# A change to a kernel

A Trainium2 kernel in raw Bass. Each change is traced through the code before it is run; then its result is given, and at the end why.

## The inputs

The reference program's inputs, by name, type and shape:

~~~text
L0_attn_hidden_states: float32 [8, 512, 512]
L0_attn_w_q: float32 [512, 512]
L0_attn_w_kv: float32 [64, 512]
L0_attn_w_proj: float32 [512, 512]
L0_attn_b_proj: float32 [512]
L0_ffn_gate_w: float32 [32, 512]
L0_ffn_gate_bias: float32 [32]
L0_ffn_fc1_w: float32 [256, 512]
L0_ffn_fc2_w: float32 [512, 256]
L0_ffn_w1: float32 [32, 256, 256]
L0_ffn_w2: float32 [32, 256, 256]
L0_ffn_shared_up_w: float32 [1024, 512]
L0_ffn_shared_down_w: float32 [512, 1024]
~~~

## The kernel

This version passes the check below. Parts that the changes do not touch are left out, as marked.

~~~python
import numpy as np
import concourse.bass as bass
from concourse import mybir
from contextlib import ExitStack
F32 = mybir.dt.float32
F32R = mybir.dt.float32r
U32 = mybir.dt.uint32
I32 = mybir.dt.int32
ALU = mybir.AluOpType
ACT = mybir.ActivationFunctionType
AX = mybir.AxisListType
P = 128
B, S, D = 8, 512, 512
T = B * S
TB = S // P
G = T // P
KC = D // P
NH, HD = 16, 32
LAT, INTER, E = 256, 256, 32
# ... lines 20 to 25 left out
FG = LAT + E
# ... lines 27 to 32 left out
BASE = 16
# ... lines 34 to 39 left out
def at(i, per, n):
    return i * per + (BASE + n)
# ... lines 42 to 59 left out
def front(nc, x, consts, fc1g, xnt_hi, xnt_lo, rows, cst, logits):
    with ExitStack() as ctx:
# ... lines 62 to 65 left out
        R = 2
# ... lines 67 to 78 left out
        half = sb("f_half", [P, TB])
        tmp = sb("f_tmp", [P, TB])
        rstd = sb("f_rstd", [P, TB])
        pt = [ctx.enter_context(nc.psum_tensor(f"f_pt{c}", [P, S], F32)) for c in range(KC)]
        pf = [ctx.enter_context(nc.psum_tensor(f"f_pf{i}", [P, S], F32)) for i in range(TB)]
# ... lines 84 to 101 left out
        def first(i):
            return isinstance(i, int) and i == 0
        @block.sync
        def _(sp):
            for s_ in xnt_saved:
                sp.sem_inc(s_, 16 * BASE)
# ... lines 108 to 118 left out
            for u in range(R):
                sp.wait_ge(xnt_saved[u], stored(B // R - 1, u))
                sp.wait_ge(xl_saved[u], xl_stored(B // R - 1, u))
        @block.scalar
        def _(act):
            for s_ in (hi_made, half_made, xl_made):
                act.sem_inc(s_, BASE)
            for s_ in xl_saved:
                act.sem_inc(s_, 16 * BASE)
# ... lines 128 to 132 left out
            def root(i, u):
                act.wait_ge(veps_made, after(i, u, 1, 1))
                nc.scalar.activation(half[:, :], veps[:, :], ACT.Sqrt, scale=0.25).then_inc(half_made, 1)
# ... lines 136 to 142 left out
            def latent(i, u):
# ... lines 144 to 150 left out
                act.dma_start(rows[bass.ds(i * R * S + u * S, S), 0:LAT].rearrange("(i p) l -> p i l", p=P),
                              xl[u % R][:, :, 0:LAT]).then_inc(xl_saved[u % R], 16)
            pipeline(act, ((0, root), (1, high), (2, latent)), B // R, R)
            act.wait_ge(cst_in, 16)
        @block.tensor
        def _(pe):
            pe.sem_inc(xnt_done, BASE)
            pe.sem_inc(fc_done, BASE)
            pe.wait_ge(ident_in, 16)
            def turn(i, u):
                pe.wait_ge(lo_made, after(i, u, KC, 0))
                for t in range(TB):
                    pe.wait_ge(xn_made, after(i, u, TB, t + 1))
                    for c in range(KC):
                        mm = pe.transpose(pt[c][:, t * P:(t + 1) * P], xn[:, t, c * P:(c + 1) * P], ident)
                    mm.then_inc(xnt_done, 1)
            def multiply(i, u):
                if first(i) and u == 0:
                    pe.wait_ge(wlo_made, 1)
                pe.wait_ge(lo_made, after(i, u, KC, KC))
                for t in range(TB):
                    pe.wait_ge(xl_made, after(i, u - 1, TB, t + 1))
                    for c in range(KC):
                        tok = slice(t * P, (t + 1) * P)
                        mm = three(pe, pf[t][:, 0:FG], (hi[u % R][:, c, tok], lo[u % R][:, c, tok]),
                                   (whi[:, c, :], wlo[:, c, :]), c == 0, c == KC - 1)
                    mm.then_inc(fc_done, 1)
            pipeline(pe, ((1, turn), (2, multiply)), B // R, R)
        @block.vector
        def _(dve):
            for s_ in (veps_made, xn_made, lo_made, lg_made, chain):
                dve.sem_inc(s_, BASE)
            NC = 3 * TB
            def statistics(i, u):
# ... lines 185 to 193 left out
                nc.vector.tensor_scalar(veps[:, :], mv[:, :, 1], EPS, None, ALU.add).then_inc(veps_made, 1)
            def normalise(i, u):
                dve.wait_ge(half_made, after(i, u, 1, 1))
                dve.wait_ge(veps_made, after(i, u, 1, 1))
                nc.vector.reciprocal(tmp[:, :], half[:, :]).then_inc(chain, 1)
# ... lines 199 to 201 left out
                nc.vector.scalar_tensor_tensor(out=tmp[:, :], in0=tmp[:, :], scalar=0.25, in1=half[:, :],
                                               op0=ALU.mult, op1=ALU.add).then_inc(chain, 1)
# ... lines 204 to 210 left out
            def low(i, u):
                dve.wait_ge(fc_done, after(i, u - R, TB, TB))
                if not first(i):
# ... lines 214 to 218 left out
            def copy_logits(i, u):
                for t in range(TB):
                    dve.wait_ge(xl_made, after(i, u, TB, t + 1))
                    nc.vector.tensor_copy(logits[:, bass.ds(i * R * TB + (u * TB + t), 1), :],
# ... lines 223 to 225 left out
            pipeline(dve, ((0, statistics), (1, low), (0, normalise), (2, copy_logits)), B // R, R)
def routing(nc, xnt_hi, xnt_lo, xh, xlo, bias, cst, logits, rows, slots_sb, pads_sb, empty, xs, experts_dram, halves, proj_in_sb, wproj):
    with ExitStack() as ctx:
# ... lines 229 to 232 left out
        R, W = 4, 2048
# ... lines 234 to 257 left out
        before = [sb(f"r_before{i}", [P, G, E]) for i in range(2)]
# ... lines 259 to 267 left out
        pt = [ctx.enter_context(nc.psum_tensor(f"r_pt{c}", [P, S], F32)) for c in range(4)]
# ... lines 269 to 277 left out
        def _(sp):
# ... lines 279 to 285 left out
            sp.dma_start(proj_in_sb, wproj).then_inc(proj_in, 16)
            for halves_of in (xnt_hi, xnt_lo):
                sp.dma_start(halves_of[B], halves_of[0]).then_inc(copied, 16)
# ... lines 289 to 299 left out
        def _(pool):
# ... lines 301 to 304 left out
            pool.dma_start(xs[FULL_TILES * P:SLOTS, :].rearrange("(a p) r -> p a r", p=P),
                           empty[:, :].unsqueeze(1).broadcast_to([P, E, ROW])).then_inc(tail_sent, 16)
            nc.gpsimd.tensor_copy(tagged[:, :, E:E + 1].bitcast(U32), cst[:, COL["token"]].unsqueeze(2)).then_inc(named, 1)
# ... lines 308 to 321 left out
        def _(pe):
            pe.wait_ge(picked_made, 1)
            pe.wait_ge(rounded, 2)
            for h in range(2):
                half_g = slice(h * G // 2, (h + 1) * G // 2)
# ... lines 327 to 329 left out
        def _(dve):
# ... lines 331 to 342 left out
            link(nc.vector.tensor_scalar(score[:, :, :], score[:, :, :], 1.0, None, ALU.add))
            link(nc.vector.reciprocal(score[:, :, :], score[:, :, :]))
            link(nc.vector.tensor_tensor(biased[:, :, :], score[:, :, :],
                                         bia[:, :].unsqueeze(1).broadcast_to([P, G, E]), ALU.add))
            link(nc.vector.tensor_reduce(per_group(first_g), grouped(biased), AX.X, ALU.max))
            link(nc.vector.tensor_tensor(grouped(equal), grouped(biased),
                                         per_group(first_g).unsqueeze(2).broadcast_to([P, G * NG, GE]), ALU.is_equal))
            link(nc.vector.scalar_tensor_tensor(out=grouped(other), in0=grouped(equal), scalar=-BIG, in1=grouped(biased),
                                                op0=ALU.mult, op1=ALU.add))
            link(nc.vector.tensor_reduce(per_group(second_g), grouped(other), AX.X, ALU.max))
            link(nc.vector.tensor_reduce(per_group(twice_g), grouped(equal), AX.X, ALU.add))
            link(nc.vector.tensor_scalar(per_group(twice_g), per_group(twice_g), 2.0, None, ALU.is_lt))
            link(nc.vector.scalar_tensor_tensor(out=per_group(twice_g), in0=per_group(twice_g), scalar=-BIG,
                                                in1=per_group(first_g), op0=ALU.mult, op1=ALU.add))
            link(nc.vector.tensor_tensor(per_group(second_g), per_group(second_g), per_group(twice_g), ALU.max))
            link(nc.vector.tensor_tensor(per_group(first_g), per_group(first_g), per_group(second_g), ALU.add))
            mine = first_g[:, :, :].unsqueeze(3).broadcast_to([P, G, NG, NG])
            theirs = first_g[:, :, :].unsqueeze(2).broadcast_to([P, G, NG, NG])
            earlier = (cst[:, COL["earlier"]].rearrange("p (a b) -> p a b", a=NG).unsqueeze(1)
                       .broadcast_to([P, G, NG, NG]))
# ... lines 363 to 365 left out
            link(nc.vector.tensor_tensor(beats[:, :, :, :], beats[:, :, :, :], ties[:, :, :, :], ALU.add))
            link(nc.vector.tensor_reduce(per_group(twice_g), beats[:, :, :, :].rearrange("p g a b -> p (g a) b"),
                                         AX.X, ALU.add))
            link(nc.vector.tensor_scalar(per_group(twice_g), per_group(twice_g), float(TOPG), -BIG, ALU.is_ge, ALU.mult))
            link(nc.vector.tensor_tensor(grouped(biased), grouped(biased),
                                         per_group(twice_g).unsqueeze(2).broadcast_to([P, G * NG, GE]), ALU.add))
# ... lines 372 to 381 left out
            link(nc.vector.tensor_reduce(token_sum[:, :], score[:, :, :], AX.X, ALU.add))
            link(nc.vector.reciprocal(token_sum[:, :], token_sum[:, :]))
            link(nc.vector.scalar_tensor_tensor(out=tagged[:, :, 0:E], in0=score[:, :, :], scalar=ROUTED_SCALE,
                                                in1=token_sum[:, :].unsqueeze(2).broadcast_to([P, G, E]),
# ... lines 386 to 394 left out
            for k in (1, 2, 4, 8, 16):
                a, z = before[now], before[1 - now]
                link(nc.vector.tensor_copy(z[:, 0:k, :], a[:, 0:k, :]))
                link(nc.vector.tensor_tensor(z[:, k:G, :], a[:, k:G, :], a[:, 0:G - k, :], ALU.add))
                now = 1 - now
            earlier_tiles = before[now]
            link(nc.vector.tensor_tensor(count[:, :], earlier_tiles[:, G - 1, :], pt[3][:, (G // 2 - 1) * E:G // 2 * E], ALU.add))
            link(nc.vector.tensor_scalar(count_i[:, :], count[:, :], float(P - 1), None, ALU.add))
# ... lines 403 to 406 left out
            for k in (1, 2, 4, 8, 16):
                a, z = tiles[now], tiles[1 - now]
                link(nc.vector.tensor_copy(z[:, 0:k], a[:, 0:k]))
                link(nc.vector.tensor_tensor(z[:, k:E], a[:, k:E], a[:, 0:E - k], ALU.add))
# ... lines 411 to 414 left out
            link(nc.vector.tensor_tensor(other[:, :, :], earlier_tiles[:, :, :],
                                         start[:, :].unsqueeze(1).broadcast_to([P, G, E]), ALU.add))
            for h in range(2):
                gs = slice(h * G // 2, (h + 1) * G // 2)
                link(nc.vector.tensor_tensor(other[:, gs, :], other[:, gs, :],
                                             pt[h][:, :].rearrange("p (g e) -> p g e", e=E), ALU.add))
            link(nc.vector.scalar_tensor_tensor(out=other[:, :, :], in0=other[:, :, :], scalar=1.0, in1=picked[:, :, :],
                                                op0=ALU.add, op1=ALU.mult))
# ... lines 423 to 425 left out
            link(nc.vector.tensor_scalar(slots_sb[:, :, :], top8[:, :, :], -1.0, None, ALU.add))
            link(nc.vector.tensor_tensor(pad[0][:, :], start[:, :], count[:, :], ALU.add))
            link(nc.vector.tensor_scalar(pad[0][:, :], pad[0][:, :], cst[:, COL["lane"]], None, ALU.add))
            link(nc.vector.scalar_tensor_tensor(out=pad[1][:, :], in0=end[:, :], scalar=float(P), in1=pad[0][:, :],
                                                op0=ALU.mult, op1=ALU.is_le))
            link(nc.vector.scalar_tensor_tensor(out=pad[0][:, :], in0=pad[1][:, :], scalar=float(2 * SLOTS),
                                                in1=pad[0][:, :], op0=ALU.mult, op1=ALU.add))
            link(nc.vector.tensor_copy(pads_sb[:, :], pad[0][:, :]))
            link(nc.vector.tensor_tensor(owner[:, :, :], end[:, :].unsqueeze(1).broadcast_to([P, 3, E]),
                                         cst[:, COL["tile"]].unsqueeze(2).broadcast_to([P, 3, E]), ALU.is_le))
            link(nc.vector.tensor_reduce(expert_f[:, :], owner[:, :, :], AX.X, ALU.add))
# ... lines 437 to 439 left out
PACE = B * NH * TB // (G // 2)
HC = NH // KC
SHALF = S // 2
ROWS = [3, 2, 1, 0]
SPC = [0, 128, 384, 768]
NSP = 10 * P
PTC = {0: (0, 0), 1: (512, 128), 3: (896, 384), 2: (1024, 256)}
# ... lines 447 to 454 left out
U_ORDER += ["q0", "kv", "vt"]
QK_AT = {"q1": 0, "q2": 1, "q3": 2, "q0": 3, "kv": 4}
# ... lines 457 to 459 left out
def middle(nc, x, bproj, xnt_hi, xnt_lo, xh, xlo, rows, wq, wkv, wproj, wup, wdown, cst, slots_sb, pads_sb, empty, xs, sums, partial):
    with ExitStack() as ctx:
# ... lines 462 to 465 left out
        def pb(name):
            return ctx.enter_context(nc.psum_tensor(name, [P, S], F32))
# ... lines 468 to 473 left out
        kv = sb("m_kv", [P, S])
        q = sb("m_q", [P, S])
        rot = sb("m_rot", [P, S])
        qhi = sb("m_qhi", [P, S], F32R)
        qlo = sb("m_qlo", [P, S], F32R)
        qs = sb("m_qs", [96, 2, HC, S], F32R)
        ks = sb("m_ks", [96, S], F32R)
# ... lines 481 to 486 left out
        ot = sb("m_ot", [P, KC, S])
        relu = sb("m_relu", [P, SHALF])
        sq = sb("m_sq", [P, SHALF])
        sqhi = sb("m_sqhi", [P, 2, SHALF], F32R)
        sqlo = sb("m_sqlo", [P, 2, SHALF], F32R)
        res = sb("m_res", [P, TB, D])
        bp = sb("m_bp", [P, D])
# ... lines 494 to 499 left out
        psY = [pb(f"m_psY{i}") for i in range(2)]
        dve_passed, pool_passed, sp_passed = sem("m_dve_passed"), sem("m_pool_passed"), sem("m_sp_passed")
        u_done, s_done, t_done, pv_done = sem("m_u_done"), sem("m_s_done"), sem("m_t_done"), sem("m_pv_done")
        y_step, y_done = sem("m_y_step"), sem("m_y_done")
# ... lines 504 to 508 left out
        sq_made, sqlo_made, res_made, y_out = sem("m_sq_made"), sem("m_sqlo_made"), sem("m_res_made"), sem("m_y_out")
        xh_in, xlo_in, bp_in, res_in = sem("m_xh_in"), sem("m_xlo_in"), sem("m_bp_in"), sem("m_res_in")
        qs_in = [[sem(f"m_qs_in{u}_{j}") for j in range(HC)] for u in range(2)]
        saved = sem("m_saved")
# ... lines 513 to 520 left out
        def stacked(b, c):
            return b * (2 * NQ) + (16 * BASE + NQ * (c // 2 + c % 2))
# ... lines 523 to 525 left out
        def _(sp):
            def load_tokens(b, h):
                tok = slice(h * SHALF, (h + 1) * SHALF)
                for to, src, landed in ((xh, xnt_hi, xh_in), (xlo, xnt_lo, xlo_in)):
                    sp.dma_start(to[:, :, tok].bitcast(F32),
                                 src[bass.ds(b, 1)].rearrange("a p c s -> (a p) c s")[:, :, tok]).then_inc(landed, 16)
# ... lines 532 to 543 left out
                    move(j, 2, qlo)
            for j in range(HC):
                sp.sem_inc(qs_in[0][j], 16 * BASE - NQ)
                sp.sem_inc(qs_in[1][j], 16 * BASE)
            sp.dma_start(bp[:, :], bproj.partition_broadcast(P)).then_inc(bp_in, 16)
# ... lines 549 to 555 stand in the diff
                sp.wait_ge(u_done, at(b, NU, U_AT["q3"] + 1))
                load_tokens(b + 1, 0)
                stack(b, 3, b)
                sp.wait_ge(u_done, at(b, NU, U_AT["up15"] + 1))
                load_tokens(b + 1, 1)
                stack(b + 1, 0, b)
            for landed, value in (*((a, stacked(B, 0)) for a in qs_in[0]), (xh_in, 32 * B), (xlo_in, 32 * B)):
                sp.wait_ge(landed, value)
        @block.gpsimd
        def _(pool):
            for a in sums:
                pool.dma_start(a[T:T + SPARE, :], empty[:, 0:LAT]).then_inc(zeroed, 16)
            with pool.Fori(0, G // 2) as i:
# ... lines 569 to 571 left out
                def fill(j):
                    pool.indirect_dma_start(out=xs, out_offset=bass.IndirectOffsetOnAxis(ap=pidx[:, j:j + 1], axis=0),
                                            in_=empty[:, :], in_offset=None, bounds_check=SLOTS - 1,
                                            oob_is_err=False).then_inc(pads_sent, 16)
                for a in sums:
                    pool.dma_start(a[bass.ds(i * 2 * P, 2 * P), :].rearrange("(g p) l -> p g l", p=P),
                                   empty[:, 0:LAT].unsqueeze(1).broadcast_to([P, 2, LAT])).then_inc(zeroed, 16)
                for u in range(2):
                    pool.dma_start(row[u][:, :], rows[bass.ds(i * 2 * P + u * P, P), :]).then_inc(row_in[u], 16)
                    nc.gpsimd.tensor_copy(idx[u][:, :].unsqueeze(1),
                                          slots_sb[:, bass.ds(i * 2 + u, 1), :]).then_inc(idx_made[u], 1)
                nc.gpsimd.tensor_copy(pidx[:, :], pads_sb[:, bass.ds(i * 2, 2)]).then_inc(pidx_made, 1)
                for u in range(2):
# ... lines 585 to 587 left out
                    for k in range(TOPK):
                        pace(u * TOPK + k)
                        pool.indirect_dma_start(out=xs, out_offset=bass.IndirectOffsetOnAxis(ap=idx[u][:, k:k + 1], axis=0),
# ... lines 591 to 600 left out
        def _(act):
            for s_ in (exp_done, relu_made, sqhi_made, ta_out, tb_out, o_out):
                act.sem_inc(s_, BASE)
            act.sem_inc(qk_copied, BASE - 2)
            act.sem_inc(hi_made, BASE - 2)
            act.sem_inc(saved, 16 * BASE)
            def copy_out(b, name):
                act.wait_ge(u_done, at(b, NU, U_AT[name] + 1))
                if name == "kv":
                    act.wait_ge(v_made, at(b, 1, 0))
                    act.wait_ge(lo_made, at(b, NQK, QK_AT["kv"] + 1 - NQK))
                else:
                    act.wait_ge(lo_made, at(b, NQK, QK_AT[name] if name in ("q2", "q3") else 0 if name == "q1" else QK_AT["q3"] + 1))
                nc.scalar.activation((kv if name == "kv" else q)[:, :], psU[:, :], ACT.Copy).then_inc(qk_copied, 1)
            def high(b, name):
                act.wait_ge(rotated, at(b, NQK, QK_AT[name] + 1))
                if name == "kv":
                    act.wait_ge(s_done, at(b, NH * TB, NH * TB))
                    nc.scalar.activation(ks[:, :], kv[0:96, :], ACT.Copy).then_inc(hi_made, 1)
                else:
                    c = int(name[1:])
                    bb, cc = before(b if c else b + 1, c)
                    for j in range(HC):
                        act.wait_ge(qs_in[cc % 2][j], stacked(bb, cc))
                    nc.scalar.activation(qhi[:, :], q[:, :], ACT.Copy).then_inc(hi_made, 1)
            for name in ("q0", "kv"):
# ... lines 627 to 633 stand in the diff
                    if i == ROWS[0]:
                        act.wait_ge(inv_made, at(b, NH, h - 1))
                    cols = sc[:, h % 2, SPC[i]:SPC[i] + (i + 1) * P]
                    nc.scalar.activation(cols, cols, ACT.Exp, bias=low[:, h % 2, i:i + 1], scale=-1.0,
                                         accum_out=total[:, h % 2, i:i + 1]).then_inc(exp_done, 1)
                def tb(h):
                    act.wait_ge(t_done, at(b, 3 * NH, 3 * h + 2))
                    nc.scalar.activation(pt[:, h % HC, 512:1024], psT[1][:, :], ACT.Copy).then_inc(tb_out, 1)
                def ta(h, c):
                    act.wait_ge(t_done, at(b, 3 * NH, 3 * h + (1 if c == 0 else 3)))
                    if c == 0:
                        act.wait_ge(pv_done, at(b, KC, h // HC))
                        nc.scalar.activation(pt[:, h % HC, 0:512], psT[0][:, :], ACT.Copy).then_inc(ta_out, 1)
                    else:
# ... lines 648 to 654 stand in the diff
                    act.wait_ge(sq_made, at(b, NH, s))
                    act.wait_ge(sqhi_made, at(b, NH, s))
                    nc.scalar.activation(relu[:, :], psU[:, 0:SHALF], ACT.Relu).then_inc(relu_made, 1)
                    act.wait_ge(relu_made, at(b, NH, s + 1))
                    act.wait_ge(y_step, at(b, NH, s - 1))
                    nc.scalar.activation(sqhi[:, s % 2, :], relu[:, :], ACT.Square).then_inc(sqhi_made, 1)
# ... lines 661 to 691 stand in the diff
            dve.sem_inc(rotated, BASE - 2)
            dve.sem_inc(lo_made, BASE - 2)
            dve.sem_inc(v_made, BASE - 1)
            for s_ in (s_out, inv_made, scaled, sq_made, sqlo_made, res_made, y_out):
                dve.sem_inc(s_, BASE)
            def rotate(b, name, parts=(0, 1)):
                n = QK_AT[name]
                x_ = kv[0:96, :] if name == "kv" else q[:, :]
                r_ = rot[0:96, :] if name == "kv" else rot[:, :]
                cos, sin = (a[0:96, :] if name == "kv" else a for a in tables["k" if name == "kv" else "q"])
                if 0 in parts:
# ... lines 703 to 705 left out
                    nc.vector.stream_shuffle(r_, x_, [(i + HD // 2) % HD for i in range(HD)]).then_inc(rot_step, 1)
                    dve.wait_ge(rot_step, at(b, 3 * NQK, 3 * n + 1))
                    nc.vector.tensor_tensor(x_, x_, cos, ALU.mult).then_inc(rot_step, 1)
                if 1 in parts:
                    nc.vector.tensor_tensor(r_, r_, sin, ALU.mult).then_inc(rot_step, 1)
                    dve.wait_ge(rot_step, at(b, 3 * NQK, 3 * n + 3))
                    nc.vector.tensor_tensor(x_, x_, r_, ALU.add).then_inc(rotated, 1)
            def low_part(b, name):
                dve.wait_ge(hi_made, at(b, NQK, QK_AT[name] + 1))
                dve.wait_ge(rotated, at(b, NQK, QK_AT[name] + 1))
                if name == "kv":
                    nc.vector.tensor_tensor(ks[HD:2 * HD, :], kv[HD:2 * HD, :], ks[HD:2 * HD, :].bitcast(F32),
# ... lines 718 to 727 left out
                nc.vector.tensor_copy(vals[:, :, :],
                                      psU[:, :].rearrange("p (t n) -> p t n", n=P)[:, :, 3 * HD:4 * HD]
                                      ).then_inc(v_made, 1)
            for name in ("q0", "kv"):
                rotate(-1, name)
# ... lines 733 to 739 stand in the diff
                    if i == ROWS[0]:
                        dve.wait_ge(t_done, at(b, 3 * NH, 3 * (h - 1)))
                        dve.wait_ge(exp_done, at(b, NH * TB, TB * (h - 1)))
                        dve.wait_ge(scaled, at(b, NH, h - 1))
                    n = (i + 1) * P
                    dve.sem_inc(dve_passed, 1)
                    nc.vector.tensor_tensor_reduce(out=sc[:, h % 2, SPC[i]:SPC[i] + n], in0=psS[k % 2][:, 0:n],
                                                   in1=mask[:, S - n:S], scale=1.0, scalar=3.0e38, op0=ALU.add,
                                                   op1=ALU.min, accum_out=low[:, h % 2, i:i + 1]).then_inc(s_out, 1)
# ... lines 749 to 756 left out
                def shared(s):
                    dve.wait_ge(relu_made, at(b, NH, s + 1))
                    dve.wait_ge(sqlo_made, at(b, NH, s))
                    nc.vector.tensor_tensor(sq[:, :], relu[:, :], relu[:, :], ALU.mult).then_inc(sq_made, 1)
                    dve.wait_ge(sq_made, at(b, NH, s + 1))
                    dve.wait_ge(sqhi_made, at(b, NH, s + 1))
# ... lines 763 to 807 stand in the diff
                pe.sem_inc(s_, BASE)
            pe.sem_inc(u_done, BASE - 3)
            def bank_free(b, name):
                k = U_AT[name]
                last, back = (U_ORDER[k - 1], 0) if k else (U_ORDER[-1], 1)
                if last.startswith("up"):
                    pe.wait_ge(relu_made, at(b, NH, int(last[2:]) + 1))
                elif last == "vt":
                    pe.wait_ge(v_made, at(b, 1, 1 - back))
                else:
# ... lines 818 to 824 stand in the diff
                    mm = three(pe, psU[:, :], (whi[:, c, :], wlo[:, c, :]), (xh[:, c, :], xlo[:, c, :]),
                               c == 0, c == KC - 1)
                mm.then_inc(u_done, 1)
            def queries(b, n):
                cols = slice(n * P, (n + 1) * P)
                project(b, f"q{n}", wq_hi[:, :, cols], wq_lo[:, :, cols])
            def turn_values(b):
                bank_free(b, "vt")
                pe.wait_ge(rotated, at(b, NQK, QK_AT["kv"] + 1))
                for i in range(TB):
                    mm = pe.transpose(psU[:, i * P:(i + 1) * P], kv[:, i * P:(i + 1) * P], ident)
                mm.then_inc(u_done, 1)
# ... lines 837 to 843 stand in the diff
                    bank_free(b, f"up{s}")
                    for c in range(KC):
                        mm = three(pe, psU[:, 0:SHALF], (up_hi[:, c, cols], up_lo[:, c, cols]),
                                   (xh[:, c, tok], xlo[:, c, tok]), c == 0, c == KC - 1)
                    mm.then_inc(u_done, 1)
                def down(s):
                    pe.wait_ge(sqhi_made, at(b, NH, s + 1))
                    pe.wait_ge(sqlo_made, at(b, NH, s + 1))
                    if s % 8 == 0:
                        pe.wait_ge(y_out, at(b, 8, s // 8 * 2))
                    for i in range(2):
                        tok = slice(i * P, (i + 1) * P)
# ... lines 856 to 864 stand in the diff
                    if i == ROWS[0]:
                        pe.wait_ge(qs_in[c % 2][h % HC], stacked(b, c))
                        if h == 0:
                            pe.wait_ge(lo_made, at(b, NQK, 0))
                            pe.wait_ge(hi_made, at(b, NQK, 0))
                    pe.wait_ge(s_out, at(b, NH * TB, k - 1))
                    n = max((i + 1) * P, 2 * P)
                    pe.matmul(psS[k % 2][:, 0:n], qs[:, c % 2, h % HC, i * P:(i + 1) * P], ks[:, 0:n],
                              start=True, stop=True).then_inc(s_done, 1)
                def transposes(h, g):
                    if g == 0:
                        pe.wait_ge(scaled, at(b, NH, h + 1))
                        pe.wait_ge(ta_out, at(b, 2 * NH, 2 * h))
                        todo = [(0, 0, i) for i in range(4)]
                    elif g == 1:
                        pe.wait_ge(tb_out, at(b, NH, h))
                        todo = [(1, 1, i) for i in range(1, 4)] + [(1, 3, 3)]
                    else:
                        pe.wait_ge(ta_out, at(b, 2 * NH, 2 * h + 1))
                        todo = [(0, 2, i) for i in range(2, 4)]
                    for bank, j, i in todo:
                        first, query = PTC[j]
                        to = (first + i * P - query) % 512
                        mm = pe.transpose(psT[bank][:, to:to + P], sc[:, h % 2, SPC[i] + j * P:SPC[i] + (j + 1) * P], ident)
                    mm.then_inc(t_done, 1)
                def values(c, key_tiles):
                    last = HC * c + HC - 1
                    for j in key_tiles:
# ... lines 893 to 900 left out
                            pe.wait_ge(ta_out, at(b, 2 * NH, 2 * last + 2))
                        first, query = PTC[j]
                        for n in range(HC):
                            mm = pe.matmul(psO[n * HD:(n + 1) * HD, query:S], vals[:, j, :], pt[:, n, first:first + S - query],
# ... lines 905 to 948 stand in the diff
def experts(nc, w1, w2, cst, experts_dram, xs, sums):
    with ExitStack() as ctx:
        def sb(name, shape, dt=F32):
            return ctx.enter_context(nc.sbuf_tensor(name, shape, dt))
        def sem(name):
            return ctx.enter_context(nc.semaphore(name))
        def pb(name):
            return ctx.enter_context(nc.psum_tensor(name, [P, S], F32))
# ... lines 957 to 966 left out
        psX, psH, psT, psY = ([pb(f"e_ps{n}{u}") for u in range(2)] for n in "XHTY")
# ... lines 968 to 972 left out
        x_turned, h_done, h_turned, y_done = sem("e_x_turned"), sem("e_h_done"), sem("e_h_turned"), sem("e_y_done")
        xt_made, ht_made, relu_made, y_made = sem("e_xt_made"), sem("e_ht_made"), sem("e_relu_made"), sem("e_y_made")
        added = [sem(f"e_added{u}") for u in range(2)]
        block = ctx.enter_context(nc.Block())
        def num(i, u, n=0):
            return i * NR + (BASE + u + n)
        def sums_done(i, u):
            return i * (16 * NR // 2) + 16 * (u // 2 + 1)
        def first(i, u, n):
            return isinstance(i, int) and i * NR + u < n
        @block.sync
        def _(sp):
# ... lines 985 to 988 left out
            for k in range(E):
                cols = slice(k * W, (k + 1) * W)
# ... lines 991 to 997 left out
        def _(act):
            for s_ in (xt_made, ht_made):
                act.sem_inc(s_, BASE)
            def load(i, u):
                if not first(i, u, NR):
                    act.wait_ge(added[u % 2], sums_done(i, u - NR))
                act.dma_start(row[u][:, :], xs[bass.ds(i * NR * P + u * P, P), :]).then_inc(row_in[u], 16)
# ... lines 1005 to 1008 left out
            def turned_h(i, u):
                act.wait_ge(h_turned, num(i, u, 1))
                act.wait_ge(y_done, num(i, u, -1))
# ... lines 1012 to 1014 left out
        def _(dve):
            for s_ in (relu_made, y_made):
                dve.sem_inc(s_, BASE)
# ... lines 1018 to 1022 left out
            def weigh(i, u):
                e = dve.value_load(table[0:1, bass.ds(i * NR + u, 1)], min_val=0, max_val=E - 1)
                dve.wait_ge(y_done, num(i, u, 1))
                if not first(i, u, NY):
                    dve.wait_ge(added[u % 2], sums_done(i, u - NY))
                nc.vector.tensor_scalar(y[u % NY][:, :], psY[u % 2][:, 0:LAT], row[u % NR][:, bass.ds(e + LAT, 1)], None,
# ... lines 1029 to 1031 left out
        def _(pool):
            def add(i, u):
                pool.wait_ge(y_made, num(i, u, 1))
                if not first(i, u, 2):
                    pool.wait_ge(added[u % 2], sums_done(i, u - 2))
                pool.sem_inc(passed, 1)
                pool.indirect_dma_start(out=sums[u % 2],
                                        out_offset=bass.IndirectOffsetOnAxis(ap=row[u % NR][:, ROW - 1:ROW].bitcast(U32), axis=0),
                                        in_=y[u % NY][:, :], in_offset=None, compute_op=ALU.add).then_inc(added[u % 2], 16)
            pipeline(pool, ((0, add),), SLOT_TILES // NR, NR)
            for u in range(2):
                pool.wait_ge(added[u], 16 * SLOT_TILES // 2)
        @block.tensor
        def _(pe):
            for s_ in (x_turned, h_done, h_turned, y_done):
                pe.sem_inc(s_, BASE)
            pe.wait_ge(table_in, 16)
            def turn_x(i, u):
                pe.wait_ge(row_in[u], i * 16 + 16)
                for c in range(LC):
                    mm = pe.transpose(psX[u % 2][:, c * P:(c + 1) * P], row[u % NR][:, c * P:(c + 1) * P], ident)
                mm.then_inc(x_turned, 1)
            expert = {}
            def load_expert(i, u):
                expert[u % NR] = pe.value_load(table[0:1, bass.ds(i * NR + u, 1)], min_val=0, max_val=E - 1)
            def product(i, u, w, out, lhs, done):
                e = expert[u % NR]
                for c in range(LC):
                    mm = pe.matmul(out[u % 2][:, 0:INTER], lhs[u % 2][:, c * P:(c + 1) * P],
                                   w[:, bass.ds(e * W + c * INTER, INTER)], start=(c == 0), stop=(c == LC - 1))
                mm.then_inc(done, 1)
# ... lines 1063 to 1066 left out
            def turn_h(i, u):
                pe.wait_ge(relu_made, num(i, u, 1))
                for c in range(IC):
                    mm = pe.transpose(psT[u % 2][:, c * P:(c + 1) * P], relu[u % 2][:, c * P:(c + 1) * P], ident)
                mm.then_inc(h_turned, 1)
            def result(i, u):
                pe.wait_ge(ht_made, num(i, u, 1))
                pe.wait_ge(y_made, num(i, u, -1))
                product(i, u, w2_sb, psY, ht, y_done)
            pipeline(pe, ((1, load_expert), (0, turn_x), (1, hidden), (3, load_expert), (2, turn_h), (3, result)),
                     SLOT_TILES // NR, NR)
def combine(nc, fc2, cst, sums, partial, out):
    R = 8
    with ExitStack() as ctx:
# ... lines 1081 to 1085 left out
        w = sb("c_w", [P, LC, D])
# ... lines 1087 to 1089 left out
        part = [sb(f"c_part{u}", [P, D]) for u in range(R)]
        psT, psO = ([ctx.enter_context(nc.psum_tensor(f"c_ps{n}{u}", [P, S], F32)) for u in range(2)] for n in "TO")
        w_in = sem("c_w_in")
        sums_in, part_in, saved = ([sem(f"c_{n}{u}") for u in range(R)] for n in ("sums_in", "part_in", "saved"))
        y_made, turned, yt_made, done, added = (sem(f"c_{n}") for n in ("y_made", "turned", "yt_made", "done", "added"))
        block = ctx.enter_context(nc.Block())
        @block.sync
        def _(sp):
            for s_ in saved:
                sp.sem_inc(s_, 16 * BASE)
            with sp.Fori(0, G // R) as i:
                for u in range(R):
                    rows = bass.ds(i * R * P + u * P, P)
# ... lines 1103 to 1105 left out
                    sp.wait_ge(saved[u], i * 16 + 16 * BASE)
                    sp.dma_start(part[u][:, :], partial[rows, :]).then_inc(part_in[u], 16)
        @block.scalar
        def _(act):
            act.sem_inc(yt_made, BASE)
# ... lines 1111 to 1115 left out
            def store(i, u):
                act.wait_ge(added, at(i, R, u + 1))
                act.dma_start(out[bass.ds(i * R * P + u * P, P), :], part[u % R][:, :]).then_inc(saved[u % R], 16)
            pipeline(act, ((0, copy_turned), (2, store)), G // R, R)
            for u in range(R):
                act.wait_ge(saved[u], 16 * (BASE + G // R))
        @block.vector
        def _(dve):
            dve.sem_inc(y_made, BASE)
            dve.sem_inc(added, BASE)
            def add_sums(i, u):
                dve.wait_ge(sums_in[u], i * 32 + 32)
                dve.wait_ge(turned, at(i, R, u - 1))
                nc.vector.tensor_tensor(y[u % 2][:, :], a[u][:, :], z[u][:, :], ALU.add).then_inc(y_made, 1)
            def add_partial(i, u):
                dve.wait_ge(done, at(i, R, u + 1))
                dve.wait_ge(part_in[u % R], i * 16 + 16 * (u // R + 1))
                nc.vector.tensor_tensor(part[u % R][:, :], psO[u % 2][:, :], part[u % R][:, :], ALU.add).then_inc(added, 1)
            pipeline(dve, ((0, add_sums), (2, add_partial)), G // R, R)
        @block.tensor
        def _(pe):
            pe.sem_inc(turned, BASE)
            pe.sem_inc(done, BASE)
            def turn(i, u):
                pe.wait_ge(y_made, at(i, R, u + 1))
                pe.wait_ge(yt_made, at(i, R, u - 1))
                for c in range(LC):
                    mm = pe.transpose(psT[u % 2][:, c * P:(c + 1) * P], y[u % 2][:, c * P:(c + 1) * P], ident)
                mm.then_inc(turned, 1)
            def multiply(i, u):
                if isinstance(i, int) and u == 0:
                    pe.wait_ge(w_in, 16)
                pe.wait_ge(yt_made, at(i, R, u + 1))
                pe.wait_ge(added, at(i, R, u - 1))
                for c in range(LC):
                    mm = pe.matmul(psO[u % 2][:, :], yt[u % 2][:, c * P:(c + 1) * P], w[:, c, :],
                                   start=(c == 0), stop=(c == LC - 1))
                mm.then_inc(done, 1)
            pipeline(pe, ((0, turn), (1, multiply)), G // R, R)
def constant_table():
# ... lines 1156 to 1159 left out
    col = np.arange(S)[None] - (S - P)
# ... lines 1161 to 1163 left out
    t = np.arange(S, dtype=f)
    freqs = (t[:, None] * inv_freq[None]).astype(f)
    base = ((np.arange(0, HD, 2, dtype=f) + f(0.4 * HD)) / f(1.4 * HD)).astype(f)
    xs = (base[None] ** ((t - S // 2) / f(128))[:, None]).astype(f)
# ... lines 1168 to 1179 left out
def build(nc, x, w_fc1_gate, gate_bias, wq, wkv, wproj, bproj, wup, wdown, w1, w2, wfc2, consts, out):
    xnt_hi = nc.dram_tensor("xnt_hi", (B + 1, P, KC, S), F32, kind="Internal").ap()
    xnt_lo = nc.dram_tensor("xnt_lo", (B + 1, P, KC, S), F32, kind="Internal").ap()
# ... lines 1183 to 1186 left out
    partial = nc.dram_tensor("partial", (T, D), F32, kind="Internal").ap()
    with ExitStack() as ctx:
        cst = ctx.enter_context(nc.sbuf_tensor("cst", [P, NCONST], F32))
        with ExitStack() as inner:
# ... lines 1191 to 1198 left out
            proj = sb("proj", [P, KC, D])
            xh, xlo = (sb(n, [P, KC, S], F32R) for n in ("xh", "xlo"))
            with ExitStack() as early:
                logits = early.enter_context(nc.sbuf_tensor("logits", [P, G, E], F32))
                front(nc, x, consts, w_fc1_gate, xnt_hi, xnt_lo, rows, cst, logits)
                routing(nc, xnt_hi, xnt_lo, xh, xlo, gate_bias, cst, logits, rows, slots_sb, pads_sb, empty, slot_rows, experts_dram,
                        [(w, *halves[n]) for n, w in (("wkv", wkv), ("wq", wq), ("wup", wup), ("wdown", wdown))],
                        proj[:, :, :].rearrange("p c n -> p (c n)"), wproj)
            middle(nc, x, bproj, xnt_hi, xnt_lo, xh, xlo, rows, halves["wq"], halves["wkv"], proj, halves["wup"], halves["wdown"],
                   cst, slots_sb, pads_sb, empty, slot_rows, sums, partial)
        experts(nc, w1, w2, cst, experts_dram, slot_rows, sums)
        combine(nc, wfc2, cst, sums, partial, out)
# ... lines 1211 to 1215 left out
def kernel(L0_attn_hidden_states, L0_attn_w_q, L0_attn_w_kv, L0_attn_w_proj, L0_attn_b_proj, L0_ffn_gate_w,
# ... lines 1217 to 1222 left out
    kv = a(L0_attn_w_kv)
    arrays = {
        "x": np.ascontiguousarray(a(L0_attn_hidden_states).reshape(T, D)),
# ... lines 1226 to 1228 left out
        "wkv": columns(np.concatenate([kv[:HD], kv[:HD], kv[:HD], kv[HD:]], 0).T, KC),
        "wproj": columns(a(L0_attn_w_proj).T, KC),
# ... lines 1231 to 1240 left out
    out = nc.dram_tensor("out", (T, D), F32, kind="ExternalOutput").ap()
    build(nc, *aps, out)
    r = run_bass_kernel_spmd(nc, [{f"in_{n}": v for n, v in arrays.items()}], core_ids=[0])
    return r.results[0]["out"].reshape(B, S, D)
~~~

## The check

Each version is built for the chip and then run in the instruction-level simulator with its race detector on. The run must end, and the outputs must be finite and agree with the reference within bounds. A version can fail by a data race, a semaphore race, a deadlock, NaN or inf, wrong values, a read of memory that it has not written, or a refusal by the build. The simulator fills memory that was never written with NaN and refuses most reads of bytes that still belong to an earlier tile.

## Change 1, to the kernel above

~~~diff
--- before.py
+++ after.py
@@ -549,7 +549,7 @@
             stack(0, 0, -1)
             with sp.Fori(0, B) as b:
                 stack(b, 1, b)
-                sp.wait_ge(saved, b * 16 + 16 * BASE)
+                sp.wait_ge(saved, b * 32 + 16 * BASE)
                 sp.dma_start(res[:, :, :], x[bass.ds(b * S, S), :].rearrange("(i p) d -> p i d", p=P)
                              ).then_inc(res_in, 16)
                 stack(b, 2, b)
@@ -627,7 +627,7 @@
                 copy_out(-1, name)
             for name in ("q0", "kv"):
                 high(-1, name)
-            with act.Fori(0, B) as b:
+            def batch(b, first):
                 def exps(h, i):
                     k = h * TB + ROWS.index(i)
                     act.wait_ge(s_out, at(b, NH * TB, k + 1))
@@ -648,7 +648,7 @@
                         nc.scalar.activation(pt[:, h % HC, 1024:1280], psT[0][:, 0:256], ACT.Copy).then_inc(ta_out, 1)
                 def keep(c):
                     act.wait_ge(pv_done, at(b, KC, c + 1))
-                    act.wait_ge(y_done, at(b, 8, 0))
+                    act.wait_ge(y_done, at(b, 4, 0))
                     nc.scalar.activation(ot[:, c, :], psO[:, :], ACT.Copy).then_inc(o_out, 1)
                 def shared(s):
                     act.wait_ge(u_done, at(b, NU, U_AT[f"up{s}"] + 1))
@@ -661,31 +661,37 @@
                 for s in range(NSLOT):
                     t = s - 1
                     if s < NH:
-                        for i in ROWS[:3]:
+                        for i in ROWS:
                             exps(s, i)
+                    if s == 2 and not first:
+                        store(b - 1, 1, at(b, 8, 0))
                     if 0 <= t < NH:
                         ta(t, 0)
-                        tb(t)
                     if s < NH:
-                        exps(s, ROWS[3])
                         shared(s)
                     if s > HC and s % HC == 1:
                         keep(s // HC - 1)
                     if s - 2 in Q_AT:
                         high(b, f"q{Q_AT[s - 2]}")
                     if 0 <= t < NH:
+                        tb(t)
                         ta(t, 2)
                     if s in Q_AT:
                         copy_out(b, f"q{Q_AT[s]}")
-                    if s == NH:
-                        copy_out(b, "q0")
+                copy_out(b, "q0")
+                copy_out(b, "kv")
                 high(b, "q0")
-                copy_out(b, "kv")
                 high(b, "kv")
-                act.wait_ge(y_out, at(b, 8, 8))
-                act.dma_start(partial[bass.ds(b * S, S), :].rearrange("(i p) d -> p i d", p=P),
-                              res[:, :, :]).then_inc(saved, 16)
-            act.wait_ge(saved, 16 * (BASE + B))
+                store(b, 0, at(b, 8, 6))
+            def store(b, half, added):
+                act.wait_ge(y_out, added)
+                act.dma_start(partial[bass.ds(b * S + half * SHALF, SHALF), :].rearrange("(i p) d -> p i d", p=P),
+                              res[:, 2 * half:2 * half + 2, :]).then_inc(saved, 16)
+            batch(0, True)
+            with act.Fori(1, B) as b:
+                batch(b, False)
+            store(B - 1, 1, at(B, 8, 0))
+            act.wait_ge(saved, 16 * (BASE + 2 * B))
         @block.vector
         def _(dve):
             dve.sem_inc(rot_step, BASE - 2 * 3)
@@ -733,7 +739,7 @@
             for name in ("q0", "kv"):
                 low_part(-1, name)
             place_values(-1)
-            with dve.Fori(0, B) as b:
+            def batch(b, first):
                 def mask_and_min(h, i):
                     k = h * TB + ROWS.index(i)
                     dve.wait_ge(s_done, at(b, NH * TB, k + 1))
@@ -763,45 +769,57 @@
                     dve.wait_ge(y_step, at(b, NH, s - 1))
                     nc.vector.tensor_tensor(sqlo[:, s % 2, :], sq[:, :], sqhi[:, s % 2, :].bitcast(F32),
                                             ALU.subtract).then_inc(sqlo_made, 1)
-                def add_result(k, i):
-                    dve.wait_ge(y_done, at(b, 8, 2 * k + i + 1))
-                    if k < 2:
-                        dve.wait_ge(res_made, at(b, 1, 1))
-                    else:
-                        dve.wait_ge(y_out, at(b, 8, 2 * (k - 2) + i + 1))
-                    r_ = res[:, 2 * (k % 2) + i, :]
-                    nc.vector.tensor_tensor(r_, psY[i][:, :], r_, ALU.add).then_inc(y_out, 1)
                 for s in range(NSLOT):
                     if s < NH:
-                        for i in ROWS:
-                            mask_and_min(s, i)
+                        mask_and_min(s, ROWS[0])
+                        mask_and_min(s, ROWS[1])
+                    if 1 <= s <= NH:
+                        shared(s - 1)
                     if s - 1 in Q_AT:
                         rotate(b, f"q{Q_AT[s - 1]}", (0,))
+                    if s < NH:
+                        mask_and_min(s, ROWS[2])
+                        mask_and_min(s, ROWS[3])
+                    if s in (0, 1) and not first:
+                        add_result(b, 6 + s - 8)
+                    if s in (9, 17):
+                        add_result(b, 2 * (s // 8 - 1))
+                        add_result(b, 2 * (s // 8 - 1) + 1)
                     if s - 2 in Q_AT:
                         rotate(b, f"q{Q_AT[s - 2]}", (1,))
-                    if 1 <= s <= NH:
-                        shared(s - 1)
                     if s < NH:
                         scale(s)
                     if s - 2 in Q_AT:
                         low_part(b, f"q{Q_AT[s - 2]}")
-                    if s == 4:
-                        dve.wait_ge(res_in, b * 16 + 16)
-                        dve.wait_ge(bp_in, 16)
-                        nc.vector.tensor_tensor(res[:, :, :], res[:, :, :], bp[:, :].unsqueeze(1).broadcast_to([P, TB, D]),
-                                                ALU.add).then_inc(res_made, 1)
-                    if s in (9, 17):
-                        add_result(s // 8 - 1, 0)
-                        add_result(s // 8 - 1, 1)
+                    if 5 <= s < 5 + TB:
+                        add_bias(b, s - 5)
                 rotate(b, "q0")
                 low_part(b, "q0")
                 rotate(b, "kv")
                 low_part(b, "kv")
-                add_result(2, 0)
-                add_result(2, 1)
+                add_result(b, 4)
+                add_result(b, 5)
                 place_values(b)
-                add_result(3, 0)
-                add_result(3, 1)
+            def add_bias(b, i):
+                dve.wait_ge(res_in, b * 16 + 16)
+                if isinstance(b, int):
+                    dve.wait_ge(bp_in, 16)
+                nc.vector.tensor_tensor(res[:, i, :], res[:, i, :], bp[:, :], ALU.add).then_inc(res_made, 1)
+            def add_result(b, n):
+                k, i = n % 8 // 2, n % 2
+                if k < 2:
+                    dve.wait_ge(y_step, at(b, NH, 8 * k + 8))
+                    dve.wait_ge(res_made, at(b, TB, TB))
+                else:
+                    dve.wait_ge(y_done, at(b, 4, n // 8 * 4 + 2 * k + i - 3))
+                    dve.wait_ge(y_out, at(b, 8, n - 3))
+                r_ = res[:, 2 * (k % 2) + i, :]
+                nc.vector.tensor_tensor(r_, psY[i][:, :], r_, ALU.add).then_inc(y_out, 1)
+            batch(0, True)
+            with dve.Fori(1, B) as b:
+                batch(b, False)
+            add_result(B, -2)
+            add_result(B, -1)
         @block.tensor
         def _(pe):
             for s_ in (s_done, t_done, pv_done, y_step, y_done):
@@ -818,7 +836,7 @@
                     pe.wait_ge(qk_copied, at(b, NQK, QK_AT[last] + 1))
             def project(b, name, whi, wlo):
                 bank_free(b, name)
-                if name == "q0" and not isinstance(b, int):
+                if name == "q0" and not (isinstance(b, int) and b < 0):
                     pe.wait_ge(xh_in, b * 32 + 32)
                     pe.wait_ge(xlo_in, b * 32 + 32)
                 for c in range(KC):
@@ -837,7 +855,7 @@
             queries(-1, 0)
             project(-1, "kv", wkv_hi, wkv_lo)
             turn_values(-1)
-            with pe.Fori(0, B) as b:
+            def batch(b, first):
                 def up(s):
                     tok = slice(s // 8 * SHALF, (s // 8 + 1) * SHALF)
                     cols = slice(s % 8 * P, (s % 8 + 1) * P)
@@ -856,9 +874,6 @@
                         mm = three(pe, psY[i][:, :], (sqhi[:, s % 2, tok], sqlo[:, s % 2, tok]),
                                    (down_hi[:, s % 8, :], down_lo[:, s % 8, :]), s % 8 == 0, s % 8 == 7)
                     mm.then_inc(y_step, 1)
-                    if s % 8 == 7:
-                        pe.wait_ge(y_step, at(b, NH, s + 1))
-                        pe.sem_inc(y_done, 2)
                 def scores(h, i):
                     k = h * TB + ROWS.index(i)
                     c = h // HC
@@ -905,44 +920,46 @@
                                            start=(j == 0), stop=(j == 2), tile_position=(0, n * HD))
                     if j == 2:
                         mm.then_inc(pv_done, 1)
-                def attention_result(k, i):
-                    pe.wait_ge(y_out, at(b, 8, 2 * (k + 1) + i + 1))
-                    tok = slice((2 * k + i) * P, (2 * k + i + 1) * P)
-                    for c in range(KC):
-                        mm = pe.matmul(psY[i][:, :], ot[:, c, tok], wproj[:, c, :], start=(c == 0), stop=(c == KC - 1))
-                    mm.then_inc(y_done, 1)
                 for s in range(NSLOT):
                     t = s - 1
                     if s < NH:
                         scores(s, ROWS[0])
                         scores(s, ROWS[1])
+                    if s >= 2:
+                        down(s - 2)
+                    if s in (0, 1) and not first:
+                        attention_result(b, 2 + s - 4)
+                    if s < NH:
+                        scores(s, ROWS[2])
+                        scores(s, ROWS[3])
+                    if 0 <= t < NH:
+                        transposes(t, 0)
                     if s > HC and s % HC == 1:
                         values(s // HC - 1, (0, 1, 3, 2))
-                    if s >= 2:
-                        down(s - 2)
-                    if s < NH:
-                        scores(s, ROWS[2])
-                    if 0 <= t < NH:
-                        transposes(t, 0)
-                    if s < NH:
-                        scores(s, ROWS[3])
-                    if 0 <= t < NH:
-                        transposes(t, 1)
                     if s < NH:
                         up(s)
                     if 0 <= t < NH:
+                        transposes(t, 1)
                         transposes(t, 2)
                     if s in Q_AT:
                         queries(b, Q_AT[s])
-                    if s == NH:
-                        queries(b, 0)
+                queries(b, 0)
                 project(b, "kv", wkv_hi, wkv_lo)
                 pe.wait_ge(o_out, at(b, KC, KC))
-                attention_result(0, 0)
-                attention_result(0, 1)
+                attention_result(b, 0)
+                attention_result(b, 1)
                 turn_values(b)
-                attention_result(1, 0)
-                attention_result(1, 1)
+            def attention_result(b, n):
+                pe.wait_ge(y_out, at(b, 8, n // 4 * 8 + n % 4 + 3))
+                tok = slice(n % 4 * P, (n % 4 + 1) * P)
+                for c in range(KC):
+                    mm = pe.matmul(psY[n % 2][:, :], ot[:, c, tok], wproj[:, c, :], start=(c == 0), stop=(c == KC - 1))
+                mm.then_inc(y_done, 1)
+            batch(0, True)
+            with pe.Fori(1, B) as b:
+                batch(b, False)
+            attention_result(B, -2)
+            attention_result(B, -1)
 NR = 16
 NY = 4
 WR = 2
~~~

### Trace

1. Hunks in order.
- SP: the wait on `saved` before the `res` load goes from `b * 16` to `b * 32`.
- Act: `Fori(0, B)` becomes `batch(0, True)` plus `Fori(1, B)`. All four `exps` come first and `tb` later. `keep` waits `y_done` at 4 per batch. `copy_out` of q0 and kv comes after the slots. The store is split into halves of `res`, the second deferred to slot 2 of the next batch.
- DVE: the same peel. `shared(s - 1)` moves between the mask pairs, `add_bias` covers one `res` row at slots 5 to 8, results 6 and 7 are deferred to slots 0 and 1 of the next batch, and `y_step` replaces `y_done` for the first four results.
- PE: the same peel. The `q0` wait condition changes, `sem_inc(y_done, 2)` goes, scores, transposes and values are reordered, and attention results 2 and 3 are deferred. Banks touched: psY, psS, psT, psO, psU.

2. `y_done` counts. The removed block raised it by 2 twice a batch; what remains is one increment per `attention_result`, 4 a batch, from base 16. Waits left: `keep` at `at(b, 4, 0)`, and `add_result` for k >= 2 at `n // 8 * 4 + 2 * k + i - 3`.
- n=4: 4-3=1. n=5: 2.
- n=-2: n%8=6, k=3, i=0, n//8=-1, so -4+6-3=-1, which is 4b+15: the third result of batch b-1.
- n=-1: 0, the fourth.
- Tail `add_result(B, -1)`: 32+16=48, and 8*4+16=48 arrive.
The counts agree.

3. Do results 0 to 3 still wait for the products in psY? `down` puts `y_step` on the last matmul of i=1. n=0 and 1 wait `at(b, 16, 8)`, n=2 and 3 wait 16. The Trainium skill's TensorE page states that matmuls complete in program order, so the increment for i=1 covers psY[0] as well. Closed by `dve.wait_ge(y_step, at(b, NH, 8 * k + 8))`.

4. `y_out`, 8 a batch, and reuse of psY.
- `attention_result` waits `n // 4 * 8 + n % 4 + 3`. n=0 gives 3 (add 2 has read psY[0]) and n=1 gives 4. n=-2 gives -8+5=-3, so 8b+13, the fifth add of batch b-1, which is add 4 reading psY[0]. n=-1 gives the sixth.
- `down(0)` waits `at(b, 8, 0)`, hence adds 6 and 7 of the previous batch. `down(8)` waits 2.
- `add_result` on its own `res` row: n=4 waits 1 (add 0 wrote row 0), n=-2 waits 8b+11 (add 2 wrote row 2).
In the tail, `at(8, 8, -3)` is 77, and 16+56+6=78 adds precede the deferred ones. No bank is written while it is still read.

5. `ot` now lives into the next batch. `attention_result(b, -2)` and `(b, -1)` read `ot` at PE slots 0 and 1; the overwrite is `keep(0)` at Act slot 5, behind `act.wait_ge(y_done, at(b, 4, 0))`, which means all four results of batch b-1. The reader's own producer wait, `o_out` at KC, stands earlier in PE program order. Ordered both ways.

6. `res` and `saved`. `store(b, 0)` waits y_out 8b+6+16, so rows 0 and 1 are final. `store(b - 1, 1)` waits `at(b, 8, 0)`, so rows 2 and 3 are final. Adds 6 and 7 write rows 2 and 3 while the first store reads rows 0 and 1: disjoint. Could the two stores, in flight on one semaphore, let SP pass early? The Trainium skill's DMA page warns that mixed partial increments fill a count. At SP's batch b exactly 2b stores exist, and 32b is their full sum. `store(b, 0)` cannot be among them, because y_out 8b+6 needs `add_bias`, which waits for `res_in`, which follows SP's wait. Final: 16*(16+16)=512=256+16*16. Sound.

7. `add_bias`: `res_made` is 4 a batch, and the wait `at(b, TB, TB)` matches. Operands are `[P, D]` with `[P, D]` in SBUF. `bp_in` is awaited only where b is an int, i.e. batch 0, which the DVE runs first.

8. Can SP stall the bias? SP runs `stack(b, 1, b)`, the `saved` wait, then the load. The `saved` wait needs Act slot 2, which needs DVE adds at slots 0 and 1, which need PE attention at slots 0 and 1, whose own waits are on y_out 8b-3 and 8b-2 from the previous batch. `Q_AT` and the body of `stack` are left out. The old bias stood at slot 4 after the same `stack(b, 1, b)`, and the new one is at slot 5, later, still after `low_part`; no tighter demand arises.

9. Deadlock, slot s by hand.
- PE: scores R0 and R1 need masks two tiles back. `down(s-2)` needs `sqhi` and `sqlo` s-1, made by Act slot s-2 and DVE slot s-1. Scores R2 and R3 need the masks R0 and R1 of this slot.
- DVE: between R1 and R2, `shared(s-1)` needs `relu_made` and `sqhi_made` s, both from Act slot s-1. `rotate` part 0 needs the copy at the end of Act slot s-1.
- Act: `exps` R3 needs DVE R3, which needs nothing from Act slot s. `ta(t,0)` needs `transposes(t,0)`, still before `up(s)`. Act `shared(s)` needs `up(s)`, `sq_made` s from DVE `shared(s-1)`, and `y_step` s-1 from `down(s-2)`, all earlier. Then `tb` needs `transposes(t,1)`, which waits only `tb_out` h of the previous head.
- `transposes(t,2)` needs `ta(t,0)`.
No cycle.

10. The values slots: s=5. `ta(4,0)` waits pv_done 1 and t_done 13. PE issues `transposes(4,0)` then `values(0)`, whose printed wait is ta_out 8, from Act slot 4. `keep(0)` follows. Lines 893 to 900 are left out, but the producers `ta` and `tb` of heads 0 to 3 all lie in Act slots 1 to 4. `tb(4)` and `ta(4,2)` write `pt` after the `pv_done` wait on the same engine.

11. DVE slots 9 and 17: add 0 waits y_step 8, from `down(7)` in PE slot 9 before R2; `sqlo` 7 was made in DVE slot 8. Slot 17 works alike with `down(15)` and DVE `shared(15)` at slot 16.

12. End of batch. Act: copy q0, copy kv, high q0, high kv. `copy_out(b, "kv")` needs only PE's projection, which needs the q0 copy; its buffer `kv` is guarded by `v_made` and `lo_made` of the previous batch. DVE `low_part(q0)` waits for `high` q0, which now sits after the kv copy: PE reaches that projection without DVE. psU order stays q0, kv, vt, as in `U_ORDER`.

13. The peel and int batch 0. `project` would once have skipped the `xh_in` wait for any int; the new condition `not (isinstance(b, int) and b < 0)` makes batch 0 wait for 32, and SP's two loads supply it. `first` as a parameter is not overwritten: `first, query = PTC[j]` is local to `transposes` and `values`. `store`, `add_bias` and `add_result` are defined before `batch` is called.

14. Weighing. Counts, banks and cross-batch buffers all close. The riskiest new access is the deferred attention result reading `ot` and writing psY inside the next batch, closed by `keep`'s `at(b, 4, 0)` and by `pe.wait_ge(y_out, at(b, 8, n // 4 * 8 + n % 4 + 3))`. What remains is risk in unseen lines such as `stack` and `pace`. The forecast is a pass.

Verdict before the run: it passes the check (chance of passing: 88 in 100).

### Result

The version passed the check. It also gave the right result on a Trainium2 chip.

## Why change 1 passed

A near version failed with a data race:

~~~text
RaceCondition: Single-core race (core 0)
READ(xh) without proper synchronization with prior op WRITE(xh) that updates m_xh_in to 32, but this READ only waited on m_xh_in >= 16. The prior op is SDMA packets on HWDGE queue of SP (qSPDynamicHW) engines 0,1,2,3,4,5,6,7,8,9,10,11,12,13,14,15 (#90 on engine 0).
Prior Instruction I-1443 :  SP DMACopy out=[dt.float32@xh_set+256:[[2048, 128], [512, 4], [1, 256]], R64[SP_bcreg0_lo:SP_bcreg0_hi]] in=[dt.float32@xnt_hi_set:R[SP_tmp_1441][[512, 512], [1, 1], [1, 256]], R64[SP_bcreg0_lo:SP_bcreg0_hi]] queue=qSPDynamicHW mode=Copy oob_is_err=True cce_op=AluOpType.bypass single_packet=False ant_dge_precooked=False  update:S[m_xh_in]+=16
[cut]
~~~

From that version to this one:

~~~diff
--- before.py
+++ after.py
@@ -837,5 +837,5 @@
             def project(b, name, whi, wlo):
                 bank_free(b, name)
-                if name == "q0" and not isinstance(b, int):
+                if name == "q0" and not (isinstance(b, int) and b < 0):
                     pe.wait_ge(xh_in, b * 32 + 32)
                     pe.wait_ge(xlo_in, b * 32 + 32)
~~~

The case could most easily have broken in the peeled first batch. In the old loop `b` was always a loop variable, and the only integer `b` was -1, so `not isinstance(b, int)` skipped the `xh_in` wait only there. `batch(0, True)` passes a second integer, 0. Its `queries(b, 0)` reads the tokens of batch 1, which SP brings in by `load_tokens(b + 1, 0)` and `load_tokens(b + 1, 1)`. Each adds 16 to `xh_in`, so both halves have landed at 32. The new condition `not (isinstance(b, int) and b < 0)` keeps `pe.wait_ge(xh_in, b * 32 + 32)` for 0.

The near version lacks only that condition. Its message names the write at `xh_set+256`, the second half, which raises `m_xh_in` to 32, and a read that "only waited on m_xh_in >= 16". The reader is cut; likely it is a batch 0 matmul of `project`. Where its 16 came from is not printed.

The deciding rule, from the code and message, agrees with the Trainium skill's DMA page: data has landed only at the full completion count. The deferred results hold as well: `keep` waits `at(b, 4, 0)` before `ot` is overwritten.

The trace in hindsight. Step 13 decided it: it named the skipped `xh_in` wait, the new condition and the 32 that two loads supply. Steps 2 to 6 close the deferred work with counts that recompute.

One false number, harmless: step 4, "16+56+6=78 adds precede". 78 is the semaphore value; 56+6=62 adds precede, and 78 still exceeds 77.

Step 14 ranks the deferred attention result as riskiest, while the near run broke at the place step 13 had closed. Step 8 leaned on the unseen body of `stack` and the value of `Q_AT`, step 10 on lines left out of `values`, and step 14 leaves `stack` and `pace` open. The simulator pass settles these doubts for the checker, and the correct chip run shows no harm there.

To carry over. When the first trip of a loop is peeled with an integer index, check every `isinstance(b, int)` test that stood for "before the loop": a wait it skips may be needed by trip 0.
